# Edge-list preparation split between start-up and the raw chunks, and the expert hidden layer's bias moved to the Vector engine

A Trainium2 kernel in raw Bass, reviewed for correctness before it was run.

## The reference

~~~python
import numpy as np
import jax
import jax.numpy as jnp
def _softmax(x, axis=-1):
    return jax.nn.softmax(x, axis=axis)
def _gelu(x):
    return jax.nn.gelu(x, approximate=True)
def _silu(x):
    return jax.nn.silu(x)
def _sigmoid(x):
    return jax.nn.sigmoid(x)
def _layernorm(x, axis=-1, eps=1e-05):
    m = jnp.mean(x, axis=axis, keepdims=True)
    v = jnp.var(x, axis=axis, keepdims=True)
    return (x - m) / jnp.sqrt(v + eps)
def _scatter_add(tgt, idx, src, axis=0):
    return tgt.at[idx].add(src)
def _segment_sum(src, seg, n):
    return jax.ops.segment_sum(src, seg, n)
kernel_name = 'mk_gnn_ffn_d1_gnn_r8_db353d'
def setup_inputs(seed: int=0):
    np.random.seed(seed)
    _w = jnp.asarray
    def _rec_inputs():
        import jax
        import jax.numpy as jnp
        _gk = jax.random.key(seed)
        x = -0.0002117 + 1 * jax.random.normal(jax.random.fold_in(_gk, 1), (12500, 256), jnp.float32)
        _s = jax.random.randint(jax.random.fold_in(_gk, 2), (100000,), 0, 12500, jnp.int32)
        _d = jax.random.randint(jax.random.fold_in(_gk, 3), (100000,), 0, 12500, jnp.int32)
        _loop = jnp.arange(12500, dtype=jnp.int32)
        src = jnp.concatenate([_s, _d, _loop])
        dst = jnp.concatenate([_d, _s, _loop])
        _o = jnp.argsort(dst, stable=True)
        src = src[_o]
        dst = dst[_o]
        edge_weight = jax.random.uniform(jax.random.fold_in(_gk, 12), (212500,), jnp.float32, 0.0, 1)
        return (x, src, dst, edge_weight)
    x, src, dst, edge_weight = _rec_inputs()
    def _L0_gnn_setup():
        import jax, jax.numpy as jnp
        import numpy as np
        N_NODES = 12500
        key = jax.random.key(seed)
        k1, k2, k3, k4, k5, k6 = jax.random.split(key, 6)
        n, e, d_in, d_out = (N_NODES, 200000, 256, 256)
        features = jax.random.normal(k1, (n, d_in), dtype=jnp.float32)
        edge_src = jax.random.randint(k2, (e,), 0, n, dtype=jnp.int32)
        edge_dst = jax.random.randint(k3, (e,), 0, n, dtype=jnp.int32)
        edge_weight = jax.random.uniform(k4, (e,), dtype=jnp.float32)
        a = 1.0 / np.sqrt(d_out)
        W = jax.random.uniform(k5, (d_out, d_in), dtype=jnp.float32, minval=-a, maxval=a)
        b = jax.random.uniform(k6, (d_out,), dtype=jnp.float32, minval=-a, maxval=a)
        return {'features': features, 'edge_src': edge_src, 'edge_dst': edge_dst, 'edge_weight': edge_weight, 'W': W, 'b': b}
    _L0_gnn_all = _L0_gnn_setup()
    _L0_gnn_in = {k: v for k, v in _L0_gnn_all.items() if k in ('W', 'b')}
    del _L0_gnn_all
    def _L0_ffn_setup():
        import math
        import jax, jax.numpy as jnp
        import numpy as np
        CAPACITY_FACTOR = 1.25
        key = jax.random.key(seed)
        ks = jax.random.split(key, 5)
        B, L, D, F, E = (8, 1024, 256, 1024, 8)
        h = jax.random.normal(ks[0], (B, L, D), dtype=jnp.float32)
        gate_w = jax.random.normal(ks[1], (D, E), dtype=jnp.float32) * 0.02
        gate_b = jnp.zeros((E,), dtype=jnp.float32)
        w1 = jax.random.normal(ks[2], (E, D, F), dtype=jnp.float32) * (1.0 / math.sqrt(D))
        b1 = jnp.zeros((E, F), dtype=jnp.float32)
        w2 = jax.random.normal(ks[3], (E, F, D), dtype=jnp.float32) * (1.0 / math.sqrt(F))
        b2 = jnp.zeros((E, D), dtype=jnp.float32)
        return {'h': h, 'gate_w': gate_w, 'gate_b': gate_b, 'w1': w1, 'b1': b1, 'w2': w2, 'b2': b2}
    _L0_ffn_all = _L0_ffn_setup()
    _L0_ffn_in = {k: v for k, v in _L0_ffn_all.items() if k in ('gate_w', 'gate_b', 'w1', 'b1', 'w2', 'b2')}
    del _L0_ffn_all
    return {'x': x, 'src': src, 'dst': dst, 'edge_weight': edge_weight, 'L0_gnn_W': _L0_gnn_in['W'], 'L0_gnn_b': _L0_gnn_in['b'], 'L0_ffn_gate_w': _L0_ffn_in['gate_w'], 'L0_ffn_gate_b': _L0_ffn_in['gate_b'], 'L0_ffn_w1': _L0_ffn_in['w1'], 'L0_ffn_b1': _L0_ffn_in['b1'], 'L0_ffn_w2': _L0_ffn_in['w2'], 'L0_ffn_b2': _L0_ffn_in['b2']}
def reference(x, src, dst, edge_weight, L0_gnn_W, L0_gnn_b, L0_ffn_gate_w, L0_ffn_gate_b, L0_ffn_w1, L0_ffn_b1, L0_ffn_w2, L0_ffn_b2):
    import jax
    import jax.numpy as jnp
    def _L0_gnn_ref(features, edge_src, edge_dst, edge_weight, W, b):
        import jax, jax.numpy as jnp
        import numpy as np
        N_NODES = 12500
        msgs = features[edge_src] * edge_weight[:, None]
        agg = jax.ops.segment_sum(msgs, edge_dst, num_segments=N_NODES)
        return agg @ W.T + b
    def _L0_ffn_ref(h, gate_w, gate_b, w1, b1, w2, b2):
        import math
        import jax, jax.numpy as jnp
        import numpy as np
        CAPACITY_FACTOR = 1.25
        B, L, D = h.shape
        E = gate_w.shape[1]
        T = B * L
        C = max(1, math.ceil(CAPACITY_FACTOR * T / E))
        x = h.reshape(T, D)
        logits = x @ gate_w + gate_b
        probs = jax.nn.softmax(logits, axis=-1)
        idx = jnp.argmax(probs, axis=-1)
        prb = jnp.take_along_axis(probs, idx[:, None], axis=1)[:, 0]
        one_hot = jax.nn.one_hot(idx, E, dtype=jnp.float32)
        pos = (jnp.cumsum(one_hot, axis=0) * one_hot).sum(-1).astype(jnp.int32) - 1
        kept = pos < C
        pos_safe = jnp.where(kept, pos, C)
        buf = jnp.zeros((E, C, D), dtype=h.dtype).at[idx, pos_safe].set(x, mode='drop')
        hmid = jax.nn.relu(jnp.einsum('ecd,edf->ecf', buf, w1) + b1[:, None, :])
        ybuf = jnp.einsum('ecf,efd->ecd', hmid, w2) + b2[:, None, :]
        pos_g = jnp.minimum(pos, C - 1)
        y_tok = ybuf[idx, pos_g] * (prb * kept)[:, None]
        y = y_tok.reshape(B, L, D)
        y = jnp.nan_to_num(y, nan=0.0, posinf=10000.0, neginf=-10000.0)
        return y
    x = x + _L0_gnn_ref(_layernorm(x, axis=-1), src, dst, edge_weight, L0_gnn_W, L0_gnn_b)
    x = x + _L0_ffn_ref(_layernorm(x, axis=-1)[None], L0_ffn_gate_w, L0_ffn_gate_b, L0_ffn_w1, L0_ffn_b1, L0_ffn_w2, L0_ffn_b2)[0]
    return x
_drawn_inputs = setup_inputs
def setup_inputs(seed=0):
    import zlib
    import numpy as np
    out = dict(_drawn_inputs(seed))
    spreads = {'L0_ffn_gate_b': (0.0, 0.1), 'L0_ffn_b1': (0.0, 0.8), 'L0_ffn_b2': (0.0, 0.724)}
    factors = {}
    for name, (base, spread) in spreads.items():
        noise = np.random.default_rng([zlib.crc32(name.encode()), seed]).standard_normal(out[name].shape)
        drawn = base * np.exp(spread * noise) if base else spread * noise
        out[name] = jnp.asarray(drawn.astype(out[name].dtype))
    for name, factor in factors.items():
        out[name] = (out[name] * factor).astype(out[name].dtype)
    return out
~~~

## The kernel before

This version passed the check below.

Parts that the change does not touch are left out, as marked.

~~~python
from collections import namedtuple
from contextlib import ExitStack
import concourse.bass as bass
from concourse import mybir
P = 128
ALU = mybir.AluOpType
ACT = mybir.ActivationFunctionType
F32 = mybir.dt.float32
I32 = mybir.dt.int32
AX_X = mybir.AxisListType.X
QWIN = 32
TWIN = 96
CAPACITY_FACTOR = 1.25
EPS = 1e-5
FLT_MAX = 3.4028234663852886e38
RAW_GROUPS = 12
LN_TILES = 4
LN_BUFS = 5
LAG_TILES = 14
HOLD = 7
AHEAD = 2
ROW = 260
X_NMR, X_RSTD, X_GAIN, X_ID = 256, 257, 258, 259
NOBODY = 1 << 20
RING = 4
HALVES = 3
PADS = 128
GWIN = 197
BIG = 1e5
POOL_LAG = 4
LAST_LAG = 2
ROWS_LAG = 5
XBUFS = 4
HBUFS = 3
FLAG_AT = 6
CHECKS = 8
DVE_ZERO = 11000
C_IDENT, C_TRI, C_IOTA = 0, 128, 256
C_RANK, C_QROW, C_TIE, C_PMOD, C_PID, C_ALL = 456, 464, 472, 480, 481, 482
def capacity_of(tokens, experts):
    return max(1, -int(-CAPACITY_FACTOR * tokens // experts))
def layout_of(n, e, experts):
    tiles = -(-n // P)
    edge_tiles = -(-e // P)
    group = -(-edge_tiles // tiles)
    chunks, ring = chunks_of(tiles, group, edge_tiles)
    columns = -(-(n + TWIN) // GWIN) * GWIN
    queue = -(-(n + PADS) // P) * P
    return dict(tiles=tiles, group=group, chunks=chunks, ring=ring, columns=columns, queue=queue,
                edge_tiles=edge_tiles)
Chunk = namedtuple("Chunk", "slot group q start size quarters buffer at free used arrived")
def chunks_of(tiles, group, edge_tiles):
    third, half = -(-group // 3), -(-group // 2)
    ring = max(RING * third, HALVES * half)
    plan = []
    for g in range(tiles):
        if RAW_GROUPS <= g < tiles - 1:
            parts = [(q, q * half, min(half, group - q * half)) for q in range(2)]
        else:
            parts = [(q, q * third, min(third, group - q * third)) for q in range(3)]
# ... lines 61 to 83 left out
def schedule_of(tiles, experts, tokens, chunks):
# ... lines 85 to 116 left out
    for t in range(-2, real - 1):
# ... lines 118 to 124 left out
            events.append(("rn", t + 1))
        if t + 2 < raw:
            events.append(("raw", t + 2))
        if 0 <= t < raw:
            events.append(("turn", t))
            events.append(("add", t))
        if moments < batches and (t + 2) * batches >= moments * (raw - 6):
            events.append(("ln", moments))
            moments += 1
        if scaled < moments - 1 or (scaled < batches and moments == batches):
            events.append(("lm", scaled))
            scaled += 1
        if 0 <= t - FLAG_AT < CHECKS:
            events.append(("check", t - FLAG_AT))
        if t < raw:
            if t == raw - 1:
                events.append(("general",))
            continue
        stage = [starts.get(t - s) for s in range(5)]
        for v, at in queue:
            if at + ROWS_LAG <= t:
                once("hl", v)
        if stage[4] is not None and stage[4] != c - 1:
            events.append(("rb", stage[4]))
        if stage[2] is not None:
# ... lines 150 to 154 left out
        if t == thirds - 3:
            events += [("x2", c), ("st", c)]
        part = None
        if pending:
            part = pending.pop(0)
# ... lines 160 to 243 left out
    for event in events:
        order.append(event)
        seen.add(event)
        if event[0] == "plan":
            first.append(event[1])
            second.append(event[1])
            if event[1] >= full:
                rows.append(event[1])
        for kind, waiting, last in (("wa", first, "l1"), ("wb", second, "z")):
            for v in list(waiting):
                if v < 2 or (last, v - 2) in seen:
# ... lines 255 to 267 left out
def gnn_moe_kernel(nc, x, src_t, dst_t, w_t, w_gnn, b_gnn, gate_w, gate_b, wfirst, wsecond, consts, pads, out,
                   sizes, F):
    N, D = x.shape
    E8 = gate_w.shape[2]
    FC = F // P
    KD = D // P
    HALF = FC // 2
    NT, G, CHUNKS, RCOLS, NC, QUEUE, REAL_COLS = (sizes[q] for q in (
        "tiles", "group", "chunks", "ring", "columns", "queue", "edge_tiles"))
    T = len(CHUNKS)
    COLS = NT * G
    LONGEST = max(c.size for c in CHUNKS)
    LAST_ROWS = N - (NT - 1) * P
    CAP = capacity_of(N, E8)
    WINDOWS = NC // GWIN
    RAW = 3 * RAW_GROUPS
    PLAN = schedule_of(NT, E8, N, CHUNKS)
    EVENTS, V, FULL, BATCHES, AFTER, TURNED, PENDING = (PLAN[q] for q in (
        "events", "visits", "full", "batches", "after", "turned", "pending"))
    OWN = {v: min(v, NT - 1) for v in range(V)}
    SEEN0 = E8 * QUEUE + P
    ROWS = SEEN0 + PADS
# ... lines 290 to 293 left out
    ln_dram = nc.dram_tensor("normed", (N, D), F32).ap()
    hbuf = nc.dram_tensor("rows_by_expert", (ROWS, ROW), F32).ap()
    with ExitStack() as ctx:
        def sb(name, shape, dt=F32):
            return ctx.enter_context(nc.sbuf_tensor(name, shape, dt))
        def sem(name):
            return ctx.enter_context(nc.semaphore(name))
# ... lines 301 to 342 left out
        ps = ctx.enter_context(nc.psum_tensor("ps", [P, 8, 512], F32))
# ... lines 344 to 352 left out
        def w1_at(b):
            return wsl[:, b, 0:KD * F].rearrange("p (k f) -> p k f", k=KD)
        def b1_at(b):
            return wsl[:, b, KD * F:W1]
        def w2_at(b):
            return wsl[:, b, W1:W1 + FC * D].rearrange("p (c d) -> p c d", c=FC)
        def b2_at(b):
            return wsl[:, b, W1 + FC * D:W1 + W2]
        def hps(c):
            return ps[:, H + c // HALF, (c % HALF) * P:(c % HALF + 1) * P]
        hid_rows = hmid[:, :, :].rearrange("p (a c) t -> p a (c t)", a=2)
# ... lines 364 to 399 left out
        s_dlink, s_general = sem("s_dlink"), sem("s_general")
        s_lnx = [sem(f"s_lnx{u}") for u in range(LN_BUFS)]
        s_lnst = [sem(f"s_lnst{u}") for u in range(LN_BUFS)]
        s_lnmv, s_lnsd, s_lnsc, s_lny = sem("s_lnmv"), sem("s_lnsd"), sem("s_lnsc"), sem("s_lny")
        s_msg = [sem(f"s_msg{u}") for u in range(RING + HALVES)]
        s_rawmv, s_rawsd, s_rawsc, s_norm = sem("s_rawmv"), sem("s_rawsd"), sem("s_rawsc"), sem("s_norm")
        s_onehot, s_shift = sem("s_onehot"), sem("s_shift")
        s_mm = [sem(f"s_mm{u}") for u in range(RING + HALVES)]
        s_pair, s_turned, s_added = sem("s_pair"), sem("s_turned"), sem("s_added")
        s_xt = [sem(f"s_xt{u}") for u in range(XBUFS)]
        s_n1, s_x2, s_mv, s_sd, s_stat, s_h, s_tr, s_hTs, s_log, s_ls, s_exp, s_choice, s_rank, s_route = (
            sem(q) for q in ("s_n1", "s_x2", "s_mv", "s_sd", "s_stat", "s_h", "s_tr", "s_hTs", "s_log", "s_ls", "s_exp", "s_choice",
                             "s_rank", "s_route"))
        s_scat = [sem(f"s_scat{u}") for u in range(2)]
        s_padrow, s_pads = sem("s_padrow"), sem("s_pads")
        s_plan = sem("s_plan")
        s_hin = [sem(f"s_hin{b}") for b in range(HBUFS)]
        s_last = [sem(f"s_last{b}") for b in range(V - FULL)]
        s_w1 = [sem(f"s_w1_{b}") for b in range(2)]
        s_w2 = [sem(f"s_w2_{b}") for b in range(2)]
        s_hf, s_ft, s_hTf, s_l1, s_relu, s_l2, s_z, s_out = (
            sem(q) for q in ("s_hf", "s_ft", "s_hTf", "s_l1", "s_relu", "s_l2", "s_z", "s_out"))
        s_hid, s_hidt = sem("s_hid"), sem("s_hidt")
        s_redo, s_redope = sem("s_redo"), sem("s_redope")
        g_col_s, g_msg, g_onehot, g_mm, g_dve = (sem(q) for q in ("g_col", "g_msg", "g_onehot", "g_mm", "g_dve"))
        r_in, r_act, r_pe, r_dve, r_out, r_go = (
            sem(q) for q in ("r_in", "r_act", "r_pe", "r_dve", "r_out", "r_go"))
        s_held = {q: sem("s_held_" + q) for q in ("sp", "act", "pe", "dve", "pool")}
        def hold(eng, name, semaphore, value):
            eng.wait_ge(semaphore, value)
            if not isinstance(value, int):
                eng.sem_inc(s_held[name], 1)
        class Links:
            def __init__(self, eng, semaphore):
                self.eng, self.semaphore, self.n = eng, semaphore, 0
            def mark(self, instruction):
                instruction.then_inc(self.semaphore, 1)
                self.n += 1
            def wait(self):
                self.eng.wait_ge(self.semaphore, self.n)
            def __call__(self, instruction):
                self.mark(instruction)
                self.wait()
        def own(n):
            return 1 if n == NT - 1 else 0
# ... lines 445 to 458 left out
        def column(k):
            return CHUNKS[k].group * G + CHUNKS[k].start
        def quarter(k, h):
            return sum(CHUNKS[k].quarters[:h])
        def added_for(n):
            return sum(c.group <= n + 1 for c in CHUNKS)
        SPANS = [(0, 3, 0, RAW_GROUPS), (RAW, 2, RAW_GROUPS, NT - 1),
# ... lines 466 to 493 left out
        LINKS_REDO = 10
        block = ctx.enter_context(nc.Block(no_gpsimd_drain=True))
        @block.sync
        def _(sp):
            early = 2 * G
            sp.dma_start(src_sb[:, 0:early], src_t[:, 0:early]).then_inc(s_src[0], 16)
            sp.dma_start(dst_i, dst_t).then_inc(s_dst, 16)
            sp.dma_start(cst[:, :], consts).then_inc(s_const, 16)
            sp.dma_start(wgt[:, :], w_t).then_inc(s_wgt, 16)
            sp.dma_start(src_sb[:, early:COLS], src_t[:, early:COLS]).then_inc(s_src[1], 16)
            def load_batch(b):
                u = b % LN_BUFS
# ... lines 506 to 527 left out
            def planned(v, which, most):
                return sp.snap(nc.values_load(
                    plan_i[0:1, 4 * v + which:4 * v + which + 1], engines=[mybir.EngineType.SP], min_val=0,
                    max_val=most, skip_runtime_bounds_check_because="the plan picks one of the queues"))
            def rows(v):
                sp.wait_ge(s_plan, v + 1)
                row = planned(v, 1, ROWS - P)
# ... lines 535 to 546 left out
            def weights1(v):
                sp.wait_ge(s_plan, v + 1)
                expert, keep = chosen[v] = planned(v, 0, E8 - 1), planned(v, 2, 1)
                if v >= 2:
                    sp.wait_ge(s_relu, 2 * (v - 1))
                sp.dma_start(wsl[:, v % 2, 0:W1], wfirst[bass.ds(expert, 1)].rearrange("e p c -> p (e c)"),
                             cond=keep < 1).then_inc(s_w1[v % 2], 16)
# ... lines 554 to 684 left out
        def _(act):
            act.wait_ge(s_memset, 1)
            flat = aggT[:, :, :].rearrange("p c k -> p (c k)")
            size = NC * KD - DVE_ZERO
            nc.scalar.activation(flat[:, 0:size], zero[:, 0:1].to_broadcast([P, size]), ACT.Copy).then_inc(s_zero, 1)
            def root(out, variance):
                return nc.scalar.activation(out, variance, ACT.Sqrt, bias=eps[0:out.shape[0], 0:1])
            def batch_roots(b):
                u, tiles = b % LN_BUFS, ln_tiles(b)
                act.wait_ge(s_lnmv, b + 1)
                root(ln_small[:, u, 0:tiles, 8], ln_small[:, u, 0:tiles, 7]).then_inc(s_lnsd, 1)
            def message_roots(t):
                n = CHUNKS[t].size
                act.wait_ge(s_rawmv, t + 1)
                root(raw_small[:, t % 2, 0:n, 8], raw_small[:, t % 2, 0:n, 7]).then_inc(s_rawsd, 1)
            def node_root(n):
                act.wait_ge(s_mv, n + 1)
                root(sd[:, own(n):own(n) + 1], mv[:, own(n), 1:2]).then_inc(s_sd, 1)
            def normalize_batch(b):
                u = b % LN_BUFS
                act.wait_ge(s_lnsc, b + 1)
                for t in range(ln_tiles(b)):
                    r = ln_rows(b, t)
# ... lines 708 to 710 left out
                last.then_inc(s_lny, 1)
                act.wait_ge(s_lny, b + 1)
                for t in range(ln_parts(b)):
                    act.dma_start(ln_dram_rows(ln_dram, b, t), ln_sbuf_rows(b, t)).then_inc(s_lnst[u], 16)
            def normalize_messages(t):
                act.wait_ge(s_rawsc, t + 1)
                for j in range(CHUNKS[t].size):
                    row = msg[:, CHUNKS[t].at + j, :]
# ... lines 719 to 721 left out
            def pair_out(t):
                act.wait_ge(*summed(t))
                nc.scalar.copy(pairs[:, t % 2, :], ps[:, t % 2, 0:D]).then_inc(s_pair, 1)
            def node_norm(n):
                act.wait_ge(s_stat, n + 1)
                row = xrow[:, n % XBUFS, :]
                nc.scalar.activation(normed_rows(n), row[:, 0:D], ACT.Identity, bias=row[:, X_NMR:X_NMR + 1],
                                     scale=row[:, X_RSTD:X_RSTD + 1]).then_inc(s_h, 1)
            def node_out(n):
                act.wait_ge(s_tr, n + 1)
                nc.scalar.copy(turned_rows(n), ps[:, tr_bank(n), 0:D].rearrange("p (k t) -> p k t", k=KD)).then_inc(s_hTs, 1)
            def exponent(n):
                act.wait_ge(s_ls, n + 1)
                nc.scalar.activation(rt[:, own(n), 2 * E8:3 * E8], rt[:, own(n), E8:2 * E8], ACT.Exp,
                                     accum_out=sc[:, own(n), 1:2]).then_inc(s_exp, 1)
            def expert_norm(v):
                act.wait_ge(rows_sem(v), rows_used(v))
                if v:
                    act.wait_ge(s_ft, v)
                row = rows_at(v)
                nc.scalar.activation(hf[:, :], row[:, 0:D], ACT.Identity, bias=row[:, X_NMR:X_NMR + 1],
                                     scale=row[:, X_RSTD:X_RSTD + 1]).then_inc(s_hf, 1)
            def expert_in(v):
                act.wait_ge(s_ft, v + 1)
                nc.scalar.copy(hTf[:, :, :], ps[:, IN, 0:D].rearrange("p (k t) -> p k t", k=KD)).then_inc(s_hTf, 1)
            def layer_rows(v):
                for half in range(2):
                    act.wait_ge(s_l1, 2 * v + half + 1)
                    nc.scalar.copy(hid_rows[:, half, :], ps[:, H + half, :]).then_inc(s_hid, 1)
            def relu(v):
                for c in range(FC):
                    if c % HALF == 0:
                        act.wait_ge(s_hidt if v < TURNED else s_l1, 2 * v + c // HALF + 1)
                    last = nc.scalar.activation(hmid[:, c, :], hps(c), ACT.Relu, bias=b1_at(v % 2)[:, c:c + 1])
                    if c % HALF == HALF - 1:
                        last.then_inc(s_relu, 1)
            for kind, *key in EVENTS:
                if kind == "raw":
                    message_roots(key[0])
                elif kind == "rn":
                    normalize_messages(key[0])
                elif kind == "ln":
                    batch_roots(key[0])
                elif kind == "lm":
                    normalize_batch(key[0])
                elif kind == "mm":
                    pair_out(key[0])
                elif kind == "x2":
# ... lines 770 to 780 left out
                elif kind == "l1" and key[0] < TURNED:
                    layer_rows(key[0])
                elif kind in ("l1", "th"):
                    relu(key[0])
            act.wait_ge(s_redo, 2)
            redo = act.value_load(flag_i[0:1, 1:2], min_val=0, max_val=1)
            with act.If(redo >= 1):
                with act.Fori(0, V) as v:
                    hold(act, "act", r_in, v * 48 + 48)
                    nc.scalar.activation(hf[:, :], hin[:, 0, 0:D], ACT.Identity, bias=hin[:, 0, X_NMR:X_NMR + 1],
                                         scale=hin[:, 0, X_RSTD:X_RSTD + 1]).then_inc(r_act, 1)
                    hold(act, "act", r_pe, v * 3 + 1)
                    nc.scalar.copy(hTf[:, :, :], ps[:, IN, 0:D].rearrange("p (k t) -> p k t", k=KD)).then_inc(r_act, 1)
                    hold(act, "act", r_pe, v * 3 + 2)
                    for c in range(FC):
                        last = nc.scalar.activation(hmid[:, c, :], hps(c), ACT.Relu, bias=b1_at(0)[:, c:c + 1])
                    last.then_inc(r_act, 1)
            with act.Else():
                act.sem_inc(s_held["act"], 1)
        @block.tensor
        def _(pe):
            pe.wait_ge(s_memset, 1)
            pe.wait_ge(s_pre, 1)
            for h in range(4):
                for first, parts, low, high in SPANS:
                    for q in range(parts):
                        start = low * G + CHUNKS[first + q].start + quarter(first + q, h)
                        last = nc.tensor.matmul(
                            ps[:, IN + h, first + q:first + q + parts * (high - low - 1) + 1:parts], ones[0:1, :],
                            rel[0:1, start:start + (high - low - 1) * G + 1:G], start=True, stop=True)
                last.then_inc(s_prepe, 1)
            def check_turn():
                pe.wait_ge(s_const, 16)
                pe.wait_ge(s_pre, 2)
                nc.tensor.transpose(ps[0:1, TR, 0:P], chk[:, 0:1], ident).then_inc(s_prepe, 1)
            def check_spread():
                pe.wait_ge(s_pre, 3)
                nc.tensor.matmul(ps[:, TR, P:P + 1], ones[0:1, :], chk[0:1, 2:3], start=True, stop=True
                                 ).then_inc(s_prepe, 1)
            def aggregate(t):
                chunk = CHUNKS[t]
                if t < RAW:
                    pe.wait_ge(s_norm, t + 1)
                else:
                    pe.wait_ge(*arrived(t))
                if t < 3 or RAW <= t < RAW + 2:
                    pe.wait_ge(s_onehot, t + 1)
                if t >= 2:
                    pe.wait_ge(s_added, t - 1)
                for i in range(chunk.quarters[0]):
                    for h in range(4):
                        if i < chunk.quarters[h]:
                            j = chunk.at + quarter(t, h) + i
                            last = nc.tensor.matmul(ps[h * QWIN:(h + 1) * QWIN, t % 2, 0:D], onehot[:, j, :],
# ... lines 835 to 845 left out
            def general():
                pe.wait_ge(s_flag, 1)
                fast = pe.value_load(flag_i[0:1, 0:1], min_val=0, max_val=1)
                with pe.If(fast < 1):
                    pe.wait_ge(s_added, RAW)
                    with pe.Fori(0, NT) as g:
                        hold(pe, "pe", g_msg, g * (16 * G) + 16 * G)
# ... lines 853 to 902 left out
            def layer1_rows(v):
                pe.wait_ge(s_hTf, v + 1)
                pe.wait_ge(s_w1[v % 2], weights_used(v))
                for half in range(2):
                    for k in range(KD):
                        last = nc.tensor.matmul(ps[:, H + half, :], hTf[:, k, :],
                                                w1_at(v % 2)[:, k, half * HALF * P:(half + 1) * HALF * P],
                                                start=k == 0, stop=k == KD - 1)
                    last.then_inc(s_l1, 1)
            def turn_layer(v):
                for c in range(FC):
                    if c % HALF == 0:
                        pe.wait_ge(s_hid, 2 * v + c // HALF + 1)
                    last = nc.tensor.transpose(hps(c), hmid[:, c, :], ident)
                    if c % HALF == HALF - 1:
                        last.then_inc(s_hidt, 1)
            def layer1(v):
                pe.wait_ge(s_hTf, v + 1)
                pe.wait_ge(s_w1[v % 2], weights_used(v))
                for c in range(FC):
# ... lines 923 to 925 left out
                    if c % HALF == HALF - 1:
                        last.then_inc(s_l1, 1)
            def layer2(v):
                pe.wait_ge(s_w2[v % 2], weights_used(v))
                if v:
                    pe.wait_ge(s_z, v)
                for c in range(FC):
                    if c % HALF == 0:
                        pe.wait_ge(s_relu, 2 * v + c // HALF + 1)
                    last = nc.tensor.matmul(ps[:, Y, 0:D], hmid[:, c, :], w2_at(v % 2)[:, c, :],
                                            start=c == 0, stop=c == FC - 1)
# ... lines 937 to 966 left out
            pe.wait_ge(s_redo, 1)
            nc.tensor.transpose(ps[0:1, TR, 0:P], tbuf[:, 0:1], ident).then_inc(s_redope, 1)
            pe.wait_ge(s_redo, 2)
            redo = pe.value_load(flag_i[0:1, 1:2], min_val=0, max_val=1)
# ... lines 971 to 990 left out
        def _(dve):
            link = Links(dve, s_dlink)
            link.mark(dve.memset(ones[:, :], 1.0))
            link.mark(dve.memset(eps[:, :], EPS))
            link.mark(dve.memset(ln_small[:, :, :, :], 0.0))
            link(dve.memset(zero[:, :], 0.0))
            link.mark(dve.memset(xrow[:, :, :], 0.0))
            link.mark(dve.memset(state[:, :], 0.0))
            link.mark(dve.memset(hots[:, :, :], 0.0))
            link(dve.memset(seen[:, :], float(SEEN0)))
            dve.sem_inc(s_memset, 1)
            flat = aggT[:, :, :].rearrange("p c k -> p (c k)")
            top = NC * KD
            link.mark(dve.memset(flat[:, top - DVE_ZERO:top - DVE_ZERO // 2], 0.0))
            dve.wait_ge(s_dst, 16)
            link(dve.tensor_copy(rel[:, :], dst_i))
            dve.sem_inc(s_pre, 1)
            link.mark(dve.memset(flat[:, top - DVE_ZERO // 2:top], 0.0))
            for h in range(4):
                dve.wait_ge(s_prepe, h + 1)
                link.mark(dve.tensor_copy(firsts[:, h, :], ps[:, IN + h, 0:T]))
            link.wait()
            link.mark(dve.tensor_copy(base_i, firsts[32:33, 0, :]))
            rel3 = rel[:, :].rearrange("p (g j) -> p g j", j=G)
            for first, parts, low, high in SPANS:
                for q in range(parts):
                    for h in range(4):
                        n, start = CHUNKS[first + q].quarters[h], CHUNKS[first + q].start + quarter(first + q, h)
                        part = rel3[:, low:high, start:start + n]
                        head = firsts[:, h, first + q:first + q + parts * (high - low - 1) + 1:parts]
                        link.mark(dve.tensor_tensor(part, part, head.unsqueeze(2).to_broadcast([P, high - low, n]),
                                                    ALU.subtract))
            dve.wait_ge(s_const, 16)
            for h in range(4):
                rows = slice(h * QWIN, (h + 1) * QWIN)
                link.mark(dve.scalar_tensor_tensor(out=offs[rows, :], in0=firsts[rows, h, :], scalar=pmod[rows, :],
                                                   in1=firsts[rows, 0, :], op0=ALU.add, op1=ALU.subtract))
            link.wait()
            lim = chk[:, 4:5]
            def check_least():
                link.mark(dve.tensor_reduce(chk[:, 3:4], rel[:, 0:REAL_COLS], AX_X, ALU.min))
            def check_most():
                link.mark(dve.tensor_reduce(lim, rel[:, 0:REAL_COLS], AX_X, ALU.max))
            def check_offsets():
                link.mark(dve.tensor_reduce(chk[:, 5:6], offs[:, :], AX_X, ALU.min))
                link.mark(dve.tensor_reduce(chk[:, 6:7], offs[:, :], AX_X, ALU.max))
            def check_limits():
                for first, parts, low, high in SPANS:
                    ahead, head = (firsts[:, h, first:first + parts * (high - low)].rearrange(
                        "p (g q) -> p g q", q=parts) for h in (1, 0))
                    link.mark(dve.scalar_tensor_tensor(
                        out=ahead, in0=iota[:, low:high].unsqueeze(2).to_broadcast([P, high - low, parts]),
                        scalar=float(P), in1=head, op0=ALU.mult, op1=ALU.subtract))
                link.wait()
                link(dve.tensor_reduce(chk[:, 7:8], firsts[:, 1, :], AX_X, ALU.max))
                link.mark(dve.tensor_scalar(lim, lim, -1.0, float(QWIN - 1), ALU.mult, ALU.add))
                link.mark(dve.tensor_scalar(chk[:, 6:7], chk[:, 6:7], -1.0, float(TWIN - 1), ALU.mult, ALU.add))
                link(dve.tensor_scalar(chk[:, 7:8], chk[:, 7:8], -1.0, float(P), ALU.mult, ALU.add))
                link(dve.tensor_reduce(chk[:, 0:1], chk[:, 3:8], AX_X, ALU.min))
                dve.sem_inc(s_pre, 1)
            def check_all():
                dve.wait_ge(s_prepe, 5)
                link(dve.tensor_reduce(chk[0:1, 1:2], ps[0:1, TR, 0:P], AX_X, ALU.min))
                link(dve.tensor_scalar(chk[0:1, 2:3], chk[0:1, 1:2], 0.0, None, ALU.is_ge))
                dve.sem_inc(s_pre, 1)
                link.mark(dve.tensor_copy(flag_i[0:1, 0:1], chk[0:1, 2:3]))
            def flag():
                dve.wait_ge(s_prepe, 6)
                link(dve.tensor_copy(flag_bc[:, :], ps[:, TR, P:P + 1]))
                link(dve.scalar_tensor_tensor(out=state[0:1, 0:E8], in0=cst[0:1, C_TIE:C_TIE + E8], scalar=-1.0,
                                              in1=seen[0:1, :], op0=ALU.mult, op1=ALU.add))
                link(dve.scalar_tensor_tensor(out=state[0:1, E8:2 * E8], in0=seen[0:1, :], scalar=1.0,
                                              in1=qrow[0:1, :], op0=ALU.mult, op1=ALU.add))
                dve.sem_inc(s_flag, 1)
            def scales(small, done):
                link(dve.reciprocal(small[:, :, 8], small[:, :, 8]))
                dve.scalar_tensor_tensor(out=small[:, :, 9], in0=small[:, :, 6], scalar=-1.0, in1=small[:, :, 8],
                                         op0=ALU.mult, op1=ALU.mult).then_inc(done, 1)
            def batch_scales(b):
                dve.wait_ge(s_lnsd, b + 1)
                scales(ln_small[:, b % LN_BUFS, 0:ln_tiles(b), :], s_lnsc)
            def message_scales(t):
                dve.wait_ge(s_rawsd, t + 1)
                scales(raw_small[:, t % 2, 0:CHUNKS[t].size, :], s_rawsc)
            def batch_moments(b):
                u, tiles = b % LN_BUFS, ln_tiles(b)
                dve.wait_ge(s_lnx[u], ln_count(b, u))
                for t in range(tiles):
                    r = ln_rows(b, t)
                    link.mark(dve.bn_stats(ln_small[0:r, u, t, 0:6], ln_buf(u)[0:r, t, :]))
                link.wait()
                for t in range(tiles):
                    r = ln_rows(b, t)
                    last = dve.bn_aggr(ln_small[0:r, u, t, 6:8], ln_small[0:r, u, t, 0:6])
                last.then_inc(s_lnmv, 1)
            def message_moments(t):
# ... lines 1087 to 1091 left out
                for j in range(size):
                    link.mark(dve.bn_stats(small[:, j, 0:6], msg[:, m + j, :]))
                link.wait()
                for j in range(size):
                    last = dve.bn_aggr(small[:, j, 6:8], small[:, j, 0:6])
# ... lines 1097 to 1116 left out
            def add(t):
# ... lines 1118 to 1125 left out
                if t == 0:
                    dve.wait_ge(s_zero, 1)
                    link.wait()
                else:
                    dve.wait_ge(s_added, t)
# ... lines 1131 to 1133 left out
            def general():
                fast = dve.value_load(flag_i[0:1, 0:1], min_val=0, max_val=1)
                with dve.If(fast < 1):
                    all_normed(dve)
                    dve.wait_ge(s_added, RAW)
                    dve.memset(aggT[:, :, :], 0.0).then_inc(g_dve, 1)
                    dve.wait_ge(g_dve, 1)
# ... lines 1141 to 1194 left out
            def choose(n):
# ... lines 1196 to 1199 left out
                link(dve.tensor_reduce(top, l8, AX_X, ALU.max))
                dve.tensor_scalar(ls, l8, top, None, ALU.subtract).then_inc(s_ls, 1)
                link(dve.scalar_tensor_tensor(out=eqr, in0=l8, scalar=top, in1=rank8, op0=ALU.is_equal, op1=ALU.mult))
                link(dve.tensor_reduce(best, eqr, AX_X, ALU.max))
# ... lines 1204 to 1221 left out
            def plan(v):
# ... lines 1223 to 1225 left out
                hot, before = hots[0:1, v % 3, :], hots[0:1, (v + 1) % 3, :]
                link.wait()
                link(dve.tensor_tensor(avail, seen[0:1, :], state[0:1, 0:E8], ALU.subtract))
                link(dve.scalar_tensor_tensor(out=tmp, in0=avail, scalar=float(P) if v < FULL else 1.0, in1=before,
                                              op0=ALU.is_ge, op1=ALU.mult))
                link(dve.scalar_tensor_tensor(out=score, in0=tmp, scalar=BIG, in1=avail, op0=ALU.mult, op1=ALU.add))
                link(dve.tensor_reduce(most, score, AX_X, ALU.max))
                link.mark(dve.tensor_scalar(enough, most, 1.0, None, ALU.is_ge))
                link(dve.tensor_scalar(hot, score, most, None, ALU.is_equal))
                link.mark(dve.scalar_tensor_tensor(out=tmp, in0=hot, scalar=enough, in1=state[0:1, E8:2 * E8],
                                                   op0=ALU.mult, op1=ALU.mult, accum_out=picks[:, 1:2]))
                link.mark(dve.scalar_tensor_tensor(out=avail, in0=hot, scalar=1.0, in1=iota[0:1, 0:E8], op0=ALU.mult,
                                                   op1=ALU.mult, accum_out=picks[:, 0:1]))
                link(dve.scalar_tensor_tensor(out=score, in0=hot, scalar=1.0, in1=before, op0=ALU.mult,
                                              op1=ALU.mult, accum_out=picks[:, 2:3]))
                both = state[0:1, :].rearrange("p (a e) -> p a e", a=2)
                link.mark(dve.scalar_tensor_tensor(out=both, in0=hot.unsqueeze(1).to_broadcast([1, 2, E8]),
                                                   scalar=float(P), in1=both, op0=ALU.mult, op1=ALU.add))
                dve.tensor_copy(plan_i[0:1, 4 * v:4 * v + 3], picks).then_inc(s_plan, 1)
            def combine(v):
                row = rows_at(v)
                dve.wait_ge(s_l2, v + 1)
                link.mark(dve.tensor_copy(ids[:, v:v + 1], row[:, X_ID:X_ID + 1]))
                link(dve.tensor_tensor(tbuf[:, :], ps[:, Y, 0:D], b2_at(v % 2), ALU.add))
                dve.scalar_tensor_tensor(out=result(v), in0=tbuf[:, :], scalar=row[:, X_GAIN:X_GAIN + 1],
                                         in1=row[:, 0:D], op0=ALU.mult, op1=ALU.add, accum_out=fin[:, v:v + 1]
                                         ).then_inc(s_z, 1)
            for t in range(3):
                prep(t)
            shift_matrix(0)
            for kind, *key in EVENTS:
                if kind == "raw":
# ... lines 1258 to 1261 left out
                    batch_moments(key[0])
                elif kind == "lm":
                    batch_scales(key[0])
                elif kind == "mm":
                    t = key[0]
                    if t + 3 < RAW:
                        prep(t + 3)
                    elif t >= RAW:
                        prep(t + 2)
                elif kind == "add":
                    shift_matrix(key[0] + 1)
                    add(key[0])
                elif kind == "check" and key[0] == 0:
                    check_least()
                elif kind == "check" and key[0] == 1:
                    check_most()
                elif kind == "check" and key[0] == 2:
                    check_offsets()
                elif kind == "check" and key[0] == 3:
                    check_limits()
                elif kind == "check" and key[0] == 5:
                    check_all()
                elif kind == "check" and key[0] == 7:
                    flag()
                elif kind == "general":
                    general()
                    for t in range(RAW, RAW + 2):
                        prep(t)
                elif kind == "x2":
                    node(key[0])
                elif kind == "st":
                    node_scale(key[0])
                elif kind == "ra":
                    choose(key[0])
                elif kind == "rb":
                    route(key[0])
                elif kind == "pads":
                    pad_rows()
                elif kind == "plan":
                    plan(key[0])
                elif kind == "z":
                    combine(key[0])
            dve.wait_ge(s_z, V)
            link(dve.tensor_scalar(fin[:, :], fin[:, :], 0.0, None, ALU.mult))
            link(dve.tensor_scalar(fin[:, :], fin[:, :], 0.0, None, ALU.is_equal))
            link(dve.tensor_reduce(tbuf[:, 0:1], fin[:, :], AX_X, ALU.min))
            dve.sem_inc(s_redo, 1)
            dve.wait_ge(s_redope, 1)
            link(dve.tensor_reduce(tbuf[0:1, 1:2], ps[0:1, TR, 0:P], AX_X, ALU.min))
            link(dve.tensor_scalar(flag_i[0:1, 1:2], tbuf[0:1, 1:2], 1.0, None, ALU.is_lt))
            dve.sem_inc(s_redo, 1)
            redo = dve.value_load(flag_i[0:1, 1:2], min_val=0, max_val=1)
            with dve.If(redo >= 1):
                with dve.Fori(0, V) as v:
                    hold(dve, "dve", r_in, v * 48 + 48)
                    hold(dve, "dve", r_pe, v * 3 + 3)
                    y, row = tbuf[:, :], hin[:, 0, :]
                    kept, low, high = (msg[:, G + j, :] for j in range(3))
                    count = [0]
                    def step(instruction):
# ... lines 1322 to 1337 left out
def kernel(**inputs):
# ... lines 1339 to 1342 left out
    N, D = x.shape
    edges = inputs["src"].shape[0]
    experts = inputs["L0_ffn_gate_w"].shape[1]
    F = inputs["L0_ffn_b1"].shape[1]
    z = layout_of(N, edges, experts)
    COLS = z["tiles"] * z["group"]
# ... lines 1349 to 1363 left out
    pads[:, X_ID] = NOBODY
    def rows(a):
        a = np.asarray(a)
        *lead, r, c = a.shape
# ... lines 1368 to 1381 left out
    args = {name: nc.dram_tensor(f"in_{name}", a.shape, mybir.dt.from_np(a.dtype), kind="ExternalInput").ap()
            for name, a in arrays.items()}
    out = nc.dram_tensor("out_x", (N, D), F32, kind="ExternalOutput").ap()
# ... lines 1385 to 1388 left out
~~~

## The change

The change shortens start-up. Only the heads, bases, steps and offsets of the first `RAW` chunks are prepared before the event loop, and the rest is done in five `list_piece` steps on the Vector engine before the checks begin. The Tensor engine broadcasts the first span's heads for all four quarters first, then those of the other spans. In the expert layers, the Vector engine adds `b1` for a whole half at once while evacuating PSUM. The Scalar engine then does one in-place ReLU per half instead of four biased ones.

~~~diff
--- before.py
+++ after.py
@@ -33,8 +33,9 @@
 XBUFS = 4
 HBUFS = 3
 FLAG_AT = 6
 CHECKS = 8
+PIECES = 5
 DVE_ZERO = 11000
 C_IDENT, C_TRI, C_IOTA = 0, 128, 256
 C_RANK, C_QROW, C_TIE, C_PMOD, C_PID, C_ALL = 456, 464, 472, 480, 481, 482
 def capacity_of(tokens, experts):
@@ -133,8 +134,10 @@
             moments += 1
         if scaled < moments - 1 or (scaled < batches and moments == batches):
             events.append(("lm", scaled))
             scaled += 1
+        if 0 <= t - FLAG_AT + PIECES < PIECES:
+            events.append(("piece", t - FLAG_AT + PIECES))
         if 0 <= t - FLAG_AT < CHECKS:
             events.append(("check", t - FLAG_AT))
         if t < raw:
             if t == raw - 1:
@@ -418,9 +421,9 @@
         s_w1 = [sem(f"s_w1_{b}") for b in range(2)]
         s_w2 = [sem(f"s_w2_{b}") for b in range(2)]
         s_hf, s_ft, s_hTf, s_l1, s_relu, s_l2, s_z, s_out = (
             sem(q) for q in ("s_hf", "s_ft", "s_hTf", "s_l1", "s_relu", "s_l2", "s_z", "s_out"))
-        s_hid, s_hidt = sem("s_hid"), sem("s_hidt")
+        s_hid, s_hidt, s_bias = sem("s_hid"), sem("s_hidt"), sem("s_bias")
         s_redo, s_redope = sem("s_redo"), sem("s_redope")
         g_col_s, g_msg, g_onehot, g_mm, g_dve = (sem(q) for q in ("g_col", "g_msg", "g_onehot", "g_mm", "g_dve"))
         r_in, r_act, r_pe, r_dve, r_out, r_go = (
             sem(q) for q in ("r_in", "r_act", "r_pe", "r_dve", "r_out", "r_go"))
@@ -748,14 +751,11 @@
                 for half in range(2):
                     act.wait_ge(s_l1, 2 * v + half + 1)
                     nc.scalar.copy(hid_rows[:, half, :], ps[:, H + half, :]).then_inc(s_hid, 1)
             def relu(v):
-                for c in range(FC):
-                    if c % HALF == 0:
-                        act.wait_ge(s_hidt if v < TURNED else s_l1, 2 * v + c // HALF + 1)
-                    last = nc.scalar.activation(hmid[:, c, :], hps(c), ACT.Relu, bias=b1_at(v % 2)[:, c:c + 1])
-                    if c % HALF == HALF - 1:
-                        last.then_inc(s_relu, 1)
+                for half in range(2):
+                    act.wait_ge(s_bias, 2 * v + half + 1)
+                    nc.scalar.activation(hid_rows[:, half, :], hid_rows[:, half, :], ACT.Relu).then_inc(s_relu, 1)
             for kind, *key in EVENTS:
                 if kind == "raw":
                     message_roots(key[0])
                 elif kind == "rn":
@@ -800,16 +800,17 @@
         @block.tensor
         def _(pe):
             pe.wait_ge(s_memset, 1)
             pe.wait_ge(s_pre, 1)
-            for h in range(4):
-                for first, parts, low, high in SPANS:
-                    for q in range(parts):
-                        start = low * G + CHUNKS[first + q].start + quarter(first + q, h)
-                        last = nc.tensor.matmul(
-                            ps[:, IN + h, first + q:first + q + parts * (high - low - 1) + 1:parts], ones[0:1, :],
-                            rel[0:1, start:start + (high - low - 1) * G + 1:G], start=True, stop=True)
-                last.then_inc(s_prepe, 1)
+            for spans in (SPANS[0:1], SPANS[1:]):
+                for h in range(4):
+                    for first, parts, low, high in spans:
+                        for q in range(parts):
+                            start = low * G + CHUNKS[first + q].start + quarter(first + q, h)
+                            last = nc.tensor.matmul(
+                                ps[:, IN + h, first + q:first + q + parts * (high - low - 1) + 1:parts], ones[0:1, :],
+                                rel[0:1, start:start + (high - low - 1) * G + 1:G], start=True, stop=True)
+                    last.then_inc(s_prepe, 1)
             def check_turn():
                 pe.wait_ge(s_const, 16)
                 pe.wait_ge(s_pre, 2)
                 nc.tensor.transpose(ps[0:1, TR, 0:P], chk[:, 0:1], ident).then_inc(s_prepe, 1)
@@ -1005,28 +1006,52 @@
             dve.wait_ge(s_dst, 16)
             link(dve.tensor_copy(rel[:, :], dst_i))
             dve.sem_inc(s_pre, 1)
             link.mark(dve.memset(flat[:, top - DVE_ZERO // 2:top], 0.0))
+            rel3 = rel[:, :].rearrange("p (g j) -> p g j", j=G)
+            def heads(some, h):
+                dve.wait_ge(s_prepe, h + 1 if some.start == 0 else h + 5)
+                link.mark(dve.tensor_copy(firsts[:, h, some], ps[:, IN + h, some]))
+            def bases(some):
+                link.mark(dve.tensor_copy(base_i[:, some], firsts[32:33, 0, some]))
+            def steps(span, q):
+                first, parts, low, high = SPANS[span]
+                for h in range(4):
+                    n, start = CHUNKS[first + q].quarters[h], CHUNKS[first + q].start + quarter(first + q, h)
+                    part = rel3[:, low:high, start:start + n]
+                    head = firsts[:, h, first + q:first + q + parts * (high - low - 1) + 1:parts]
+                    link.mark(dve.tensor_tensor(part, part, head.unsqueeze(2).to_broadcast([P, high - low, n]),
+                                                ALU.subtract))
+            def offsets(some):
+                for h in range(4):
+                    rows = slice(h * QWIN, (h + 1) * QWIN)
+                    link.mark(dve.scalar_tensor_tensor(out=offs[rows, some], in0=firsts[rows, h, some],
+                                                       scalar=pmod[rows, :], in1=firsts[rows, 0, some],
+                                                       op0=ALU.add, op1=ALU.subtract))
+            early, late = slice(0, RAW), slice(RAW, T)
             for h in range(4):
-                dve.wait_ge(s_prepe, h + 1)
-                link.mark(dve.tensor_copy(firsts[:, h, :], ps[:, IN + h, 0:T]))
+                heads(early, h)
             link.wait()
-            link.mark(dve.tensor_copy(base_i, firsts[32:33, 0, :]))
-            rel3 = rel[:, :].rearrange("p (g j) -> p g j", j=G)
-            for first, parts, low, high in SPANS:
-                for q in range(parts):
+            bases(early)
+            for q in range(3):
+                steps(0, q)
+            dve.wait_ge(s_const, 16)
+            offsets(early)
+            link.wait()
+            def list_piece(i):
+                if i == 0:
                     for h in range(4):
-                        n, start = CHUNKS[first + q].quarters[h], CHUNKS[first + q].start + quarter(first + q, h)
-                        part = rel3[:, low:high, start:start + n]
-                        head = firsts[:, h, first + q:first + q + parts * (high - low - 1) + 1:parts]
-                        link.mark(dve.tensor_tensor(part, part, head.unsqueeze(2).to_broadcast([P, high - low, n]),
-                                                    ALU.subtract))
-            dve.wait_ge(s_const, 16)
-            for h in range(4):
-                rows = slice(h * QWIN, (h + 1) * QWIN)
-                link.mark(dve.scalar_tensor_tensor(out=offs[rows, :], in0=firsts[rows, h, :], scalar=pmod[rows, :],
-                                                   in1=firsts[rows, 0, :], op0=ALU.add, op1=ALU.subtract))
-            link.wait()
+                        heads(late, h)
+                    link.wait()
+                    bases(late)
+                elif i == 1:
+                    offsets(late)
+                elif i < 4:
+                    steps(1, i - 2)
+                else:
+                    for q in range(SPANS[2][1]):
+                        steps(2, q)
+                link.wait()
             lim = chk[:, 4:5]
             def check_least():
                 link.mark(dve.tensor_reduce(chk[:, 3:4], rel[:, 0:REAL_COLS], AX_X, ALU.min))
             def check_most():
@@ -1048,15 +1073,15 @@
                 link(dve.tensor_scalar(chk[:, 7:8], chk[:, 7:8], -1.0, float(P), ALU.mult, ALU.add))
                 link(dve.tensor_reduce(chk[:, 0:1], chk[:, 3:8], AX_X, ALU.min))
                 dve.sem_inc(s_pre, 1)
             def check_all():
-                dve.wait_ge(s_prepe, 5)
+                dve.wait_ge(s_prepe, 9)
                 link(dve.tensor_reduce(chk[0:1, 1:2], ps[0:1, TR, 0:P], AX_X, ALU.min))
                 link(dve.tensor_scalar(chk[0:1, 2:3], chk[0:1, 1:2], 0.0, None, ALU.is_ge))
                 dve.sem_inc(s_pre, 1)
                 link.mark(dve.tensor_copy(flag_i[0:1, 0:1], chk[0:1, 2:3]))
             def flag():
-                dve.wait_ge(s_prepe, 6)
+                dve.wait_ge(s_prepe, 10)
                 link(dve.tensor_copy(flag_bc[:, :], ps[:, TR, P:P + 1]))
                 link(dve.scalar_tensor_tensor(out=state[0:1, 0:E8], in0=cst[0:1, C_TIE:C_TIE + E8], scalar=-1.0,
                                               in1=seen[0:1, :], op0=ALU.mult, op1=ALU.add))
                 link(dve.scalar_tensor_tensor(out=state[0:1, E8:2 * E8], in0=seen[0:1, :], scalar=1.0,
@@ -1241,8 +1266,15 @@
                 both = state[0:1, :].rearrange("p (a e) -> p a e", a=2)
                 link.mark(dve.scalar_tensor_tensor(out=both, in0=hot.unsqueeze(1).to_broadcast([1, 2, E8]),
                                                    scalar=float(P), in1=both, op0=ALU.mult, op1=ALU.add))
                 dve.tensor_copy(plan_i[0:1, 4 * v:4 * v + 3], picks).then_inc(s_plan, 1)
+            def bias(v):
+                for half in range(2):
+                    dve.wait_ge(s_hidt if v < TURNED else s_l1, 2 * v + half + 1)
+                    dve.tensor_tensor(hid_rows[:, half, :].rearrange("p (c t) -> p c t", t=P),
+                                      ps[:, H + half, :].rearrange("p (c t) -> p c t", t=P),
+                                      b1_at(v % 2)[:, half * HALF:(half + 1) * HALF].unsqueeze(2).to_broadcast(
+                                          [P, HALF, P]), ALU.add).then_inc(s_bias, 1)
             def combine(v):
                 row = rows_at(v)
                 dve.wait_ge(s_l2, v + 1)
                 link.mark(dve.tensor_copy(ids[:, v:v + 1], row[:, X_ID:X_ID + 1]))
@@ -1270,8 +1302,10 @@
                         prep(t + 2)
                 elif kind == "add":
                     shift_matrix(key[0] + 1)
                     add(key[0])
+                elif kind == "piece":
+                    list_piece(key[0])
                 elif kind == "check" and key[0] == 0:
                     check_least()
                 elif kind == "check" and key[0] == 1:
                     check_most()
@@ -1298,8 +1332,10 @@
                 elif kind == "pads":
                     pad_rows()
                 elif kind == "plan":
                     plan(key[0])
+                elif kind == "th" or (kind == "l1" and key[0] >= TURNED):
+                    bias(key[0])
                 elif kind == "z":
                     combine(key[0])
             dve.wait_ge(s_z, V)
             link(dve.tensor_scalar(fin[:, :], fin[:, :], 0.0, None, ALU.mult))
~~~

## The check

The check is the build for the chip, then a run in the instruction-level simulator with its race detector on. The run must end, and the outputs must be finite and agree with the reference within bounds. The ways it can end:

A. it passes
B. a data race: two accesses to the same memory (SBUF, PSUM or DRAM) that nothing orders, a PSUM bank conflict among them
C. a semaphore race: a wait that different increments can meet, or an increment or clear that is not ordered with a wait and can change what the wait sees
D. deadlock or hang: instructions wait on each other for ever, whether the build finds the cycle, the simulator stops, or the run times out
E. NaN or inf turns up in an output or on the way
F. wrong values: finite, but they differ from the reference by more than the check allows
G. a read of memory that was never written or still holds another tile's data, or an access out of bounds
H. the build refuses the kernel: no space, an operand or instruction that the hardware rules do not allow, or a check of the builder such as low-precision accumulation
I. the chip stops the program with an error

## The review, before the run

Sizes: N=12500 gives NT=98, G=17, RAW=36 and 208 chunks. The early columns are 0:36 and the late ones 36:208. F=1024 gives FC=8 and HALF=4.

**Bias and ReLU.**
- Counts: `bias` and `relu` each run twice per visit. `act.wait_ge(s_bias, 2 * v + half + 1)` matches `.then_inc(s_bias, 1)`, and `s_relu` still gains 2 per visit.
- `hmid`, turned visits: `layer_rows` leads to `s_hid`, the transposes, `s_hidt`, the bias write, `s_bias` and ReLU. Each half is overwritten only after its transposes have read it.
- `b1` reuse: `weights1(v)` waits `s_relu` at 2(v-1). That ReLU follows `bias(v-2)`, so the Vector read is covered.
- H banks: each half has its own bank, and PE works on the other one. The next `l1` follows ReLU through `s_hTf` or `layer2`, and ReLU now follows the bias read.
- Shapes: [P,4,128] from PSUM plus [P,4] broadcast. There is one PSUM input and the output is fp32 SBUF.
- Deadlock: `bias` sits at the same event as the old ReLU. `wa(v)` may hold SP until `th(v-2)`, which now also needs the Vector engine. ACT already depended on the Vector engine there through `node_root`. Small risk.

**List pieces.**
- Order: pieces 0 to 4 come at t=1 to 5 and check 0 at t=6. Late `rel` is first needed by `check_least` at t=6, and then by `prep(RAW)` at the `general` event, t=35. Late `offs` is first needed by `check_offsets` at t=8, and then by `shift_matrix(36)` in the add event of chunk 35. Both are late enough.
- `s_prepe`: four early increments, four late, then `check_turn` is 9 and `check_spread` is 10. The waits `h + 5`, 9 and 10 agree.
- `rel`: early `steps` write columns 0:204 after `s_prepe` reaches 4. PE's late reads start at column 204. Late `steps` follow `s_prepe` 8.
- Coverage: span 0 fills PSUM columns 0:36, and spans 1 and 2 fill 36:208. No unwritten column is read.
- `link.wait()` separates `firsts` from the instructions that read it in piece 0, and closes every piece.
- Banks IN to IN+3 must stay untouched until piece 0. The visible users are expert visits, which come after the raw chunks. The bank used by `turn` is not shown.

**Least trusted: PSUM banks IN to IN+3 at start-up.** Before, PE wrote all columns of bank `IN + h`, incremented `s_prepe`, and moved to the next bank. The Vector engine read bank h while PE filled bank h+1, and PE did not come back.

Now PE runs `for spans in (SPANS[0:1], SPANS[1:])` over the same four banks. After three early matmuls into each bank, it returns to bank IN to write columns 36:208. No wait stands between the two passes.

The Vector engine's `heads(early, 0)` waits only for `s_prepe >= 1`, then reads `ps[:, IN, 0:36]`. PE's late matmul into `ps[:, IN, 36:...]` is ordered neither before nor after that read. The other banks have the same hole: the early read of bank IN+3 needs `s_prepe >= 4`, while the late write that touches it reports 8.

The columns are disjoint, so the values would be right. The Trainium skill's PSUM page says, however, that accesses by two engines to one bank and quadrant collide even at disjoint columns, and asks for semaphores by bank. Both accesses here span all 128 partitions.

The 5500-element memset before `heads` may delay the Vector engine past much of PE's 28 small matmuls, but that is timing and not an order. Making the early reads wait for all 8 increments, or putting the late heads in other banks, would close it.

What remains uncertain is whether the detector works by bank or only by bytes.

Chances: A 29%, B 60%, C 1%, D 4%, E 1%, F 2%, G 1%, H 1%, I 1%.

Forecast: B

## The result

The version failed with a data race.

~~~text
PsumBankConflict: PSUM bank conflict (core 0): PE WRITE(ps) and the earlier DVE READ(ps) both use PSUM bank 4, partitions 0-31, and nothing orders them: the earlier instruction is DVE instruction #12 and engine PE is only synchronized with DVE instructions through #10. Two engines may not access one 2048-byte PSUM bank within the same 32-partition quadrant at the same time, reads included and whether or not their bytes overlap (here partitions 0-127 on DVE and 0-127 on PE): the bank is one single-ported RAM per partition and the hardware does not arbitrate. On trn2 the NEFF runs to completion and NRT reports TRAINIUM_NC_ERROR_TYPE_PSUM_COLLISION (NRT_EXEC_COMPLETED_WITH_ERR, code 1004), a colliding read can return corrupted data and a colliding Activation or DVE write is mostly dropped; measured for every pairing of a PE write, an Activation read or write and a DVE read or write in one block, clean across quadrants and across banks. Order the two with a semaphore wait, or put them on different banks. (neuron-cc's scheduler fences such pairs, in a pass concourse does not run; Tile serializes the accesses to each PSUM bank.)
Prior Instruction I-22622 : DVE TensorCopy wait:S[s_prepe]>=1 out=[dt.float32@wsl_set+6786:[[8720, 128], [1, 36]]] in=[dt.float32@ps_set+2048:[[4096, 128], [1, 36]]]  update:S[s_dlink]++1
Current Instruction I-14862 :  PE Matmult out=[dt.float32@ps_set+2084:[[4096, 128], [2, 85]]] in=[dt.float32@rel_set+204:[[1666, 1], [17, 85]], dt.float32@ones_set:[[128, 1], [1, 128]]] start_tensor_calc=True stop_tensor_calc=True tile_size=(32, 128) tile_position=(0, 0) 
~~~

## The repair

A later version passed the same check. Against the failing version:

~~~diff
--- before.py
+++ after.py
@@ -795,25 +795,25 @@
                     for c in range(FC):
                         last = nc.scalar.activation(hmid[:, c, :], hps(c), ACT.Relu, bias=b1_at(0)[:, c:c + 1])
                     last.then_inc(r_act, 1)
             with act.Else():
                 act.sem_inc(s_held["act"], 1)
         @block.tensor
         def _(pe):
             pe.wait_ge(s_memset, 1)
             pe.wait_ge(s_pre, 1)
-            for spans in (SPANS[0:1], SPANS[1:]):
+            for spans, banks in ((SPANS[0:1], 0), (SPANS[1:], IN)):
                 for h in range(4):
                     for first, parts, low, high in spans:
                         for q in range(parts):
                             start = low * G + CHUNKS[first + q].start + quarter(first + q, h)
                             last = nc.tensor.matmul(
-                                ps[:, IN + h, first + q:first + q + parts * (high - low - 1) + 1:parts], ones[0:1, :],
+                                ps[:, banks + h, first + q:first + q + parts * (high - low - 1) + 1:parts], ones[0:1, :],
                                 rel[0:1, start:start + (high - low - 1) * G + 1:G], start=True, stop=True)
                     last.then_inc(s_prepe, 1)
             def check_turn():
                 pe.wait_ge(s_const, 16)
                 pe.wait_ge(s_pre, 2)
                 nc.tensor.transpose(ps[0:1, TR, 0:P], chk[:, 0:1], ident).then_inc(s_prepe, 1)
             def check_spread():
                 pe.wait_ge(s_pre, 3)
                 nc.tensor.matmul(ps[:, TR, P:P + 1], ones[0:1, :], chk[0:1, 2:3], start=True, stop=True
@@ -1004,19 +1004,19 @@
             top = NC * KD
             link.mark(dve.memset(flat[:, top - DVE_ZERO:top - DVE_ZERO // 2], 0.0))
             dve.wait_ge(s_dst, 16)
             link(dve.tensor_copy(rel[:, :], dst_i))
             dve.sem_inc(s_pre, 1)
             link.mark(dve.memset(flat[:, top - DVE_ZERO // 2:top], 0.0))
             rel3 = rel[:, :].rearrange("p (g j) -> p g j", j=G)
             def heads(some, h):
                 dve.wait_ge(s_prepe, h + 1 if some.start == 0 else h + 5)
-                link.mark(dve.tensor_copy(firsts[:, h, some], ps[:, IN + h, some]))
+                link.mark(dve.tensor_copy(firsts[:, h, some], ps[:, (0 if some.start == 0 else IN) + h, some]))
             def bases(some):
                 link.mark(dve.tensor_copy(base_i[:, some], firsts[32:33, 0, some]))
             def steps(span, q):
                 first, parts, low, high = SPANS[span]
                 for h in range(4):
                     n, start = CHUNKS[first + q].quarters[h], CHUNKS[first + q].start + quarter(first + q, h)
                     part = rel3[:, low:high, start:start + n]
                     head = firsts[:, h, first + q:first + q + parts * (high - low - 1) + 1:parts]
                     link.mark(dve.tensor_tensor(part, part, head.unsqueeze(2).to_broadcast([P, high - low, n]),
~~~

## Which parts matter

Each of these was run through the same check:

- only the part of the repair at lines 804 to 804 (from `for spans in (SPANS[0:1], SPANS[1:]):`) of the failing version: failed with a data race, as before
- only the part of the repair at lines 1013 to 1013 (from `link.mark(dve.tensor_copy(firsts[:, h, some], ps[:, IN + h, some]))`) of the failing version: read memory that it had not written, or went out of bounds ("RuntimeError: Attempt to read data for psum tensor ps (id: 1) accessed memory that's uninitialized")
- the repair without its part at lines 810 to 810 (from `ps[:, IN + h, first + q:first + q + parts * (high - low - 1) + 1:parts`) of the failing version: read memory that it had not written, or went out of bounds ("RuntimeError: Attempt to read data for psum tensor ps (id: 1) accessed memory that's uninitialized")
- the repair without its part at lines 1013 to 1013 (from `link.mark(dve.tensor_copy(firsts[:, h, some], ps[:, IN + h, some]))`) of the failing version: read memory that it had not written, or went out of bounds ("RuntimeError: Attempt to read data for psum tensor ps (id: 1) accessed memory that's uninitialized")

## Why

**The fault.** The Tensor engine (PE) now visits the same four PSUM banks twice, and nothing makes it wait for the Vector engine (DVE) in between. The loop is `for spans in (SPANS[0:1], SPANS[1:]):`, and both passes write `ps[:, IN + h, ...]`. On the other side, `heads(early, h)` waits only for `s_prepe` to reach `h + 1`, then reads `ps[:, IN + h, some]`. That wait puts the read after PE's first pass on the bank. It puts nothing before PE's second pass.

**The addresses.** The DVE read starts at element 2048 of a partition, which is 4 banks of 512 fp32. It waits for `s_prepe>=1`, so h is 0 and `IN` is 4. It covers columns 0 to 35. The PE write starts at 2084, column 36 of the same bank, with step 2 and count 85. It reads `rel` from 12 × 17 = 204. This is `SPANS[1]` with q = 0 and h = 0, the first matmul of the second pass.

**The missing order.** Before both passes PE waits only for `s_memset` and `s_pre` at 1. If only memsets and copies are counted, DVE issues:
- eight memsets before `s_memset`;
- the first half of the `flat` memset, number 9;
- the `rel` copy, number 10, followed by `dve.sem_inc(s_pre, 1)`;
- the second half of the `flat` memset, number 11;
- the first `heads` copy, number 12.

This fits the message: PE knows of DVE through #10, and the read is #12. The columns are disjoint, but the conflict is judged by bank and quadrant, and both accesses span partitions 0 to 127.

The version before was safe here because PE visited each `IN + h` bank once in this loop. DVE read bank h while PE moved on to the next.

**The repair.** Three lines make one move:
- The loop pairs each pass with a bank base: `((SPANS[0:1], 0), (SPANS[1:], IN))`.
- The matmul writes `ps[:, banks + h, ...]`.
- The DVE copy reads `ps[:, (0 if some.start == 0 else IN) + h, some]`.

The early heads now sit in banks 0 to 3 and the late heads in 4 to 7. PE's second pass no longer touches a bank that DVE may be reading, so this is a cure and not only a silenced report.

The partial runs show that writer and reader must move together. The loop line alone leaves the matmul on `IN + h`, and the race remains. The read line alone, or the repair without the matmul line, makes DVE read banks 0 to 3 where the early heads were never written. The repair without the read line makes it read early columns of the `IN` banks that no pass now writes. These three runs end in an uninitialized read.

Banks 0 and 1 are also the accumulators `ps[:, t % 2, 0:D]`. The early reads come before `prep(0)`, and `aggregate(0)` waits for `s_onehot`. The line that raises `s_onehot` is left out, but the whole repair passed.

**Not involved.** The bias and ReLU rewrite, `list_piece`, its place in the event list, and the renumbered `s_prepe` waits (9 and 10) are unchanged in the passing version.

**Not settled.** The message does not say how close in time the two accesses fall. The other three banks have the same gap by reading, but the run stopped at the first report. Keeping one set of banks and making the early reads wait for `s_prepe` at 8 would also order them by reading (not run).

## On a chip

Yes, if the two accesses overlap in time: the Trainium skill's PSUM page reports that a PE write against a VectorE read in one bank and quadrant ends with status 1004, even on disjoint columns, and that colliding reads mostly return wrong data, which here could corrupt `firsts`. Whether they overlap on a given run is not shown, since the 5500-element memset before `heads` may let PE finish first, but no line of code enforces that.

## The review in hindsight

The review named the cause and the right letter. The deciding step was to follow PE back to bank `IN` in the second pass and ask what stands between that write and the early read: "No wait stands between the two passes." It then refused to count disjoint columns, or the memset's delay, as an order.

Two points are weaker. It left open "whether the detector works by bank or only by bytes", though the check's own list names "a PSUM bank conflict" under B.

One of its two remedies needs more than it says: "putting the late heads in other banks, would close it". The message puts `IN` at 4, so with one bank per quarter the only other banks are 0 to 3. The late heads must last until piece 0, which falls in trip t = 1 and follows `("add", 1)` in the event list. `aggregate` writes columns 0 to 255 of banks 0 and 1 for chunks 0 and 1, and its shown waits contain nothing from the list pieces. The late heads' columns 36 to 207 there could be overwritten before they were read (not run). The repair moves the early heads instead, which are read before `prep(0)`.

## What to carry to other kernels

When one pass over a set of PSUM banks is split into two, check that the writer's return to each bank waits for the reader of the first pass, or that this reader waits for the second pass: a semaphore from writer to reader orders only one direction. Judge the conflict by bank and 32-partition quadrant, not by columns. If the cure is to move data to other banks, move writer and reader together, and check how long the data must live there against the banks' next user.
